# A change to a kernel

A Trainium2 kernel in raw Bass. Each change is traced through the code before it is run; then its result is given, and at the end why.

## The inputs

The reference program's inputs, by name, type and shape:

~~~text
x: float32 [4, 256, 256]
ctx_512: float32 [4, 256, 64]
L0_attn_Wq: float32 [256, 256]
L0_attn_bq: float32 [256]
L0_attn_Bq: float32 [16, 256]
L0_attn_Aq: float32 [256, 16]
L0_attn_Wk: float32 [256, 256]
L0_attn_bk: float32 [256]
L0_attn_Bk: float32 [16, 256]
L0_attn_Ak: float32 [256, 16]
L0_attn_Wv: float32 [256, 256]
L0_attn_bv: float32 [256]
L0_attn_Bv: float32 [16, 256]
L0_attn_Av: float32 [256, 16]
L0_attn_Wo: float32 [256, 256]
L0_attn_bo: float32 [256]
L0_attn_Bo: float32 [16, 256]
L0_attn_Ao: float32 [256, 16]
L0_xattn_Wq: float32 [2048, 256]
L0_xattn_w_kc_q: float32 [16, 128, 192]
L0_xattn_w_kc_kv: float32 [16, 128, 64]
L0_xattn_W_qr: float32 [16, 192, 64]
L0_xattn_W_kr: float32 [16, 64, 64]
L0_xattn_Wo: float32 [256, 2048]
L0_ffn_w_gate: float32 [1024, 256]
L0_ffn_w_up: float32 [1024, 256]
L0_ffn_w_down: float32 [256, 1024]
L0_ffn_ln_weight: float32 [1024]
L1_attn_qkv_w: float32 [768, 256]
L1_attn_qkv_b: float32 [768]
L1_attn_out_w: float32 [256, 256]
L1_attn_out_b: float32 [256]
L1_attn_alibi_slopes: float32 [16]
L1_ffn_gate_w: float32 [8, 256]
L1_ffn_w1: float32 [8, 128, 256]
L1_ffn_w2: float32 [8, 256, 128]
L1_ffn_w3: float32 [8, 128, 256]
L1_ffn_ws1: float32 [128, 256]
L1_ffn_ws2: float32 [256, 128]
L1_ffn_ws3: float32 [128, 256]
~~~

## The kernel

This version passes the check below. Parts that the changes do not touch are left out, as marked.

~~~python
from contextlib import ExitStack
import numpy as np
import concourse.bass as bass
from concourse import mybir
F32 = mybir.dt.float32
BF16 = mybir.dt.bfloat16
U32 = mybir.dt.uint32
ALU = mybir.AluOpType
ACT = mybir.ActivationFunctionType
AX = mybir.AxisListType
P = 128
BATCH, SEQ, DIM = 4, 256, 256
CTX = 64
TOK = BATCH * SEQ
TT = TOK // P
DT = DIM // P
QT = SEQ // P
BANK = 512
HALF = TOK // BANK
# ... lines 20 to 32 left out
        self.sem = sem
# ... lines 34 to 40 left out
        self.nc, self.ctx, self.io = nc, ctx, io
# ... lines 42 to 44 left out
    def counter(self, name):
        if name not in self.counters:
            self.counters[name] = Signal(self.ctx.enter_context(self.nc.semaphore(name)))
        return self.counters[name]
def load_stage(c):
    nc, io = c.nc, c.io
    c.ps = c.ctx.enter_context(nc.psum_tensor("ps", [P, 8, BANK], F32))
    c.x = c.sbuf("x", [P, TT, DIM])
    c.xnT = c.sbuf("xnT", [P, DT, TOK])
    c.ident = c.sbuf("ident", [P, P])
    c.identb = c.sbuf("identb", [P, P], BF16)
    c.qs = c.sbuf("qs", [P, ITEMS, 4, SEQ], BF16)
    c.ks = c.sbuf("ks", [P, ITEMS, 4, SEQ], BF16)
# ... lines 58 to 65 left out
            sp.dma_start(c.ident[:, :], io["ident"]).then_inc(const_in.sem, 16)
# ... lines 67 to 139 left out
    nc, io = c.nc, c.io
# ... lines 141 to 144 left out
    loaded, prod, fold = c.counter("lora_in"), c.counter("lora_prod"), c.counter("lora_fold")
# ... lines 146 to 170 left out
    for k, part in enumerate(((0, 0, 0, 1, 1, 2), (0, 1, 2, 0, 1, 0))[w]):
        sp.dma_start(dst[:, k], parts[:, part, :]).then_inc(stored.sem, 16)
def qkv_stage(c, st, name, wq, wk, wv, bias_io, scr_q, scr_k):
    nc, io = c.nc, c.io
    v = st.enter_context(nc.sbuf_tensor(f"{name}_v", [P, TT, DIM], F32))
    with ExitStack() as tmp:
# ... lines 177 to 186 left out
        with nc.Block() as block:
# ... lines 188 to 199 left out
            def _(pool):
                for g, (w, ot, half) in enumerate(groups):
                    cols = slice(half * BANK, (half + 1) * BANK)
# ... lines 203 to 258 left out
def attention_stage(c, name, hd, shared_k, scale, v, scr_q, scr_k, av_all, alibi=False):
    nc, io = c.nc, c.io
    rows = TERMS * hd
# ... lines 262 to 268 left out
    ST0, AV0, OUT0, EX0 = 2 * ITEMS, ITEMS, 1, 2
    with ExitStack() as st:
        def sb(n, shape, dt=F32):
            return st.enter_context(nc.sbuf_tensor(f"{name}_{n}", shape, dt))
        qs = c.qs
        ks = c.ks[:, :, 0:NK, :]
        vs = sb("vs", [P, ITEMS, QT, NK, SCOLS])
        pt = sb("pt", [P, 2, QT, 4 * SEQ])
        one8 = sb("one8", [P, 4 * QT])
        nm = sb("nm", [P, ITEMS, 4 * QT])
        nms = sb("nms", [P, ITEMS, 2, 4 * QT], BF16)
        mT = sb("mT", [MAXR, ITEMS, P], BF16)
# ... lines 281 to 290 left out
        m_in = [c.counter(f"at_m{i}") for i in range(ITEMS)]
        v_in = c.counter("at_v_in")
        s_done, mx_done = c.counter("at_s"), c.counter("at_mx")
# ... lines 294 to 310 left out
        with nc.Block() as block:
# ... lines 312 to 356 left out
            def _(dve):
# ... lines 358 to 378 left out
                def maximum(it, i, hh):
                    n = it * ITEMS + i
                    dve.wait_ge(s_done.sem, s_done.at(4 * n + hh + 1))
                    dve.tensor_reduce(nm[:, i, QT * hh:QT * hh + QT],
                                      c.ps[:, hh % 2, :].rearrange("p (t k) -> p t k", t=QT),
                                      AX.X, ALU.max, negate=True).then_inc(mx_done.sem, 1)
                def outputs(it, i):
                    n = it * ITEMS + i
                    dve.wait_ge(av_done.sem, av_done.at(AV0 + n + 1))
                    dve.tensor_scalar(av_all[:, i % per_seq, bass.ds(seq_of(it, i) * SEQ, SEQ)],
                                      c.ps[:, 6, 0:SEQ], 1.0, None, ALU.mult).then_inc(out_done.sem, 1)
                def body(it, last):
                    for i in range(ITEMS):
                        for hh in range(4):
                            ahead(maximum, it, i + LAG, last, hh)
                        outputs(it, i)
# ... lines 395 to 400 left out
            def _(act):
                def max_rows(it, i):
                    n = it * ITEMS + i
                    act.wait_ge(tr_done.sem, tr_done.at(n + 1))
                    act.activation(mT[:, i, :], c.ps[0:MAXR, 7, 0:P], ACT.Copy)\
                        .then_inc(mt_done.sem, 1)
                    act.wait_ge(mt_done.sem, mt_done.at(n + 1))
                    act.dma_start(qs[s_rows:P, i, :, :], mT[:, i, :]).then_inc(m_in[i].sem, 16)
                def exponentials(it, i, kt):
                    n = it * ITEMS + i
                    act.wait_ge(av_done.sem, av_done.at(AV0 + n - 1))
                    act.wait_ge(st_done.sem, st_done.at(ST0 + 2 * n + kt + 1))
                    act.activation(pt[:, i % 2, kt, :],
                                   c.ps[:, 2 + 2 * kt:4 + 2 * kt, :].rearrange("p b n -> p (b n)"),
                                   ACT.Exp, scale=scale).then_inc(exp_done.sem, 1)
                def body(it, last):
                    for i in range(ITEMS):
                        ahead(exponentials, it, i + 1, last, 0)
                        ahead(max_rows, it, i + TLAG, last)
                        ahead(exponentials, it, i + 1, last, 1)
# ... lines 421 to 426 left out
            def _(pe):
                def is_first(it, i):
                    return isinstance(it, int) and it == 0 and i == 0
                def scores(it, i, hh):
                    n = it * ITEMS + i
                    kh = 0 if shared_k else hh
                    if hh == 0:
                        pe.wait_ge(in_q[i].sem, in_q[i].at((it + 1) * 32))
                    if not is_first(it, i) or hh > 1:
                        pe.wait_ge(mx_done.sem, mx_done.at(4 * n + hh - 1))
                    if alibi:
                        pe.matmul(c.ps[:, hh % 2, :], c.identb[:, :], maskb[:, 0, :],
                                  start=True, stop=False)
                    for qt in range(QT):
                        mm = pe.matmul(c.ps[:, hh % 2, qt * SEQ:(qt + 1) * SEQ],
                                       qs[0:s_rows, i, hh, qt * P:(qt + 1) * P], ks[0:s_rows, i, kh, :],
                                       start=not alibi, stop=not alibi or qt == QT - 1)
                    mm.then_inc(s_done.sem, 1)
                def max_transpose(it, i):
                    n = it * ITEMS + i
                    if not is_first(it, i):
                        pe.wait_ge(mt_done.sem, mt_done.at(n))
                    pe.wait_ge(nl_done.sem, nl_done.at(n + 1))
                    pe.matmul(c.ps[0:MAXR, 7, 0:P], nms[:, i, :, :].rearrange("p a b -> p (a b)"),
                              c.identb[:, :], start=True, stop=True).then_inc(tr_done.sem, 1)
                def scores_t(it, i, kt):
                    n = it * ITEMS + i
                    if kt == 0:
                        pe.wait_ge(m_in[i].sem, m_in[i].at((it + 1) * 16))
                    pe.wait_ge(exp_done.sem, exp_done.at(EX0 + 2 * n - 1 + kt))
                    for hh in range(0, 4, 2):
                        bank = 2 + 2 * kt + hh // 2
                        if alibi:
                            pe.matmul(c.ps[:, bank, :], c.identb[:, :], maskb[:, 1 + kt, :],
                                      start=True, stop=False)
                        if shared_k:
                            mm = pe.matmul(c.ps[:, bank, :], ks[:, i, 0, kt * P:(kt + 1) * P],
                                           qs[:, i, hh:hh + 2, :].rearrange("p h q -> p (h q)"),
                                           start=True, stop=True)
                        else:
                            for h in range(hh, hh + 2):
                                mm = pe.matmul(c.ps[:, bank, (h % 2) * SEQ:(h % 2 + 1) * SEQ],
                                               ks[:, i, h, kt * P:(kt + 1) * P], qs[:, i, h, :],
                                               start=not alibi, stop=not alibi or h % 2 == 1)
                    mm.then_inc(st_done.sem, 1)
                def product(it, i, kt):
                    n = it * ITEMS + i
                    if kt == 0:
                        pe.wait_ge(v_in.sem, v_in.at(n + 1))
                        pe.wait_ge(out_done.sem, out_done.at(OUT0 + n))
                    pe.wait_ge(exp_done.sem, exp_done.at(EX0 + 2 * n + kt + 1))
                    for hh in range(4):
                        mm = pe.matmul(c.ps[SCOLS * hh:SCOLS * (hh + 1), 6, 0:SEQ],
                                       vs[:, i, kt, 0 if shared_k else hh, :],
                                       pt[:, i % 2, kt, hh * SEQ:(hh + 1) * SEQ],
                                       start=(kt == 0), stop=(kt == QT - 1))
                    if kt == QT - 1:
                        mm.then_inc(av_done.sem, 1)
# ... lines 485 to 494 left out
                def body(it, last):
                    for i in range(ITEMS):
                        ahead(scores, it, i + LAG, last, 0)
                        ahead(scores_t, it, i + 1, last, 0)
                        ahead(scores, it, i + LAG, last, 1)
                        product(it, i, 0)
                        ahead(max_transpose, it, i + TLAG, last)
                        ahead(scores, it, i + LAG, last, 2)
                        product(it, i, 1)
                        ahead(scores, it, i + LAG, last, 3)
                        ahead(scores_t, it, i + 1, last, 1)
# ... lines 506 to 524 left out
def normalise_stage(c, st, name, groups, hd, av_all, wo, bias_io):
    nc, io = c.nc, c.io
    heads = 4 * groups
    nb = groups * P // BANK
    with ExitStack() as tmp:
        def sb(n, shape, dt=F32):
            return tmp.enter_context(nc.sbuf_tensor(f"{name}_{n}", shape, dt))
        rec = sb("rec", [P, TT, heads])
        on = sb("on", [P, TT, heads, hd])
# ... lines 534 to 543 left out
        with nc.Block() as block:
# ... lines 545 to 576 left out
            def _(dve):
# ... lines 578 to 583 left out
                for t in range(TT):
                    dve.wait_ge(tr_done.sem, tr_done.at(t + 1))
                    dve.reciprocal(rec[:, t, :], out_view(t)[:, :, hd:hd + 1].squeeze(2)).then_inc(rec_done.sem, 1)
# ... lines 587 to 599 left out
            if wo is not None:
                @block.sync
                def _(sp):
                    sp.dma_start(bo[:, :], io[bias_io][3:4, :].broadcast_to([P, DIM])).then_inc(bias_in.sem, 16)
                @block.gpsimd
                def _(pool):
                    pool.wait_ge(bias_in.sem, bias_in.at(16))
                    pool.tensor_tensor(c.x[:, :, :], c.x[:, :, :],
                                       bo[:, :].unsqueeze(1).broadcast_to([P, TT, DIM]), ALU.add)\
                        .then_inc(xb_done.sem, 1)
                @block.scalar
                def _(act):
                    for t in range(TT):
                        act.wait_ge(t2_done.sem, t2_done.at(t + 1))
                        act.activation(onT[:, :, t * P:(t + 1) * P],
                                       c.ps[:, 4 + t % 2, 0:DIM].rearrange("p (t n) -> p t n", t=DT),
                                       ACT.Copy).then_inc(onT_done.sem, 1)
        for s in (tr_done, rec_done, on_done, x_done):
            s.done(TT)
        if wo is not None:
# ... lines 620 to 623 left out
PAIRS = 8
HK, DCQ, R = 128, 192, 64
def context_stage(c, st):
    nc, io = c.nc, c.io
    kvr = st.enter_context(nc.sbuf_tensor("m_kvr", [P, TT, CTX], F32))
    kvT = st.enter_context(nc.sbuf_tensor("m_kvT", [P, TOK], F32))
    with ExitStack() as tmp:
        def sb(n, shape, dt=F32):
            return tmp.enter_context(nc.sbuf_tensor(f"mc_{n}", shape, dt))
        raw = sb("raw", [P, TT, CTX])
        rot = sb("rot", [P, TT, CTX])
        tab = sb("tab", [P, 2, QT, CTX])
        t1 = sb("t1", [P, TT, CTX])
        loaded, step, tr = c.counter("mc_in"), c.counter("mc_step"), c.counter("mc_tr")
        half = CTX // 2
        with nc.Block() as block:
            @block.sync
            def _(sp):
# ... lines 642 to 645 left out
                sp.dma_start(tab[:, :, :, :], io["rope_k"]).then_inc(loaded.sem, 16)
            @block.vector
            def _(dve):
                def by_seq(a):
                    return a.rearrange("p (b t) d -> p b (t d)", t=QT)
                def table(k):
                    return tab[:, k, :, :].rearrange("p t d -> p (t d)").unsqueeze(1)\
                        .broadcast_to([P, BATCH, QT * CTX])
                dve.memset(kvT[:, :], 0.0).then_inc(step.sem, 1)
                dve.wait_ge(loaded.sem, 64)
                dve.tensor_tensor(by_seq(t1[:, :, :]), by_seq(raw[:, :, :]), table(0), ALU.mult)\
                    .then_inc(step.sem, 1)
                dve.tensor_tensor(by_seq(rot[:, :, :]), by_seq(rot[:, :, :]), table(1), ALU.mult)\
                    .then_inc(step.sem, 1)
                dve.wait_ge(step.sem, 3)
                dve.tensor_tensor(kvr[:, :, :], t1[:, :, :], rot[:, :, :], ALU.add).then_inc(step.sem, 1)
                dve.wait_ge(tr.sem, 1)
                dve.tensor_copy(kvT[0:CTX, :], c.ps[0:CTX, 0:2, :].rearrange("p b n -> p (b n)"))\
# ... lines 664 to 666 left out
            def _(pe):
                pe.wait_ge(step.sem, 4)
                for t in range(TT):
                    mm = pe.transpose(c.ps[0:CTX, t // 4, (t % 4) * P:(t % 4 + 1) * P], kvr[:, t, :],
                                      c.ident[:, :])
                mm.then_inc(tr.sem, 1)
    return kvr, kvT
def mla_stages(c):
    nc, io = c.nc, c.io
    layer_norm(c, "ln2")
    with ExitStack() as st:
        kvr, kvT = context_stage(c, st)
        def sb(n, shape, dt=F32):
            return st.enter_context(nc.sbuf_tensor(f"m_{n}", shape, dt))
        ctxn = sb("ctxn", [P, PAIRS, TOK])
        nw = sb("nw", [P, PAIRS, DIM])
        with ExitStack() as tmp:
            mla_pairs(c, tmp, kvr, kvT, ctxn, nw)
        y_done, x_done = c.counter("mo_y"), c.counter("mo_x")
        with nc.Block() as block:
            @block.tensor
            def _(pe):
                for t in range(TT):
                    for p in range(PAIRS):
                        mm = pe.matmul(c.ps[:, t, 0:DIM], ctxn[:, p, t * P:(t + 1) * P], nw[:, p, :],
                                       start=(p == 0), stop=(p == PAIRS - 1))
                    mm.then_inc(y_done.sem, 1)
            @block.vector
            def _(dve):
                for t in range(TT):
                    dve.wait_ge(y_done.sem, t + 1)
                    dve.tensor_tensor(c.x[:, t, :], c.ps[:, t, 0:DIM], c.x[:, t, :], ALU.add)\
                        .then_inc(x_done.sem, 1)
                dve.wait_ge(x_done.sem, TT)
def mla_pairs(c, st, kvr, kvT, ctxn, nw):
    nc, io = c.nc, c.io
    def sb(n, shape, dt=F32):
        return st.enter_context(nc.sbuf_tensor(f"mp_{n}", shape, dt))
    wq2, wkq = sb("wq2", [P, 2, DIM]), sb("wkq", [P, 2, DCQ])
    wr = sb("wr", [P, 2, 3, 2 * R])
    wkr = sb("wkr", [P, 2 * R])
    wkv, wo = sb("wkv", [P, 2, CTX]), sb("wo", [P, 2, DIM])
    tab = sb("tab", [P, 2, 3, SEQ])
    mp = sb("mp", [P, DT, 2 * DCQ])
    qcs = sb("qcs", [P, HALF, 3, 2, BANK])
# ... lines 712 to 749 stand in the diff
                sp.dma_start(wq2[:, :, :], io["m_wq"][p]).then_inc(w_a.sem, 16)
                sp.dma_start(wkq[:, :, :], io["m_wkq"][p]).then_inc(w_a.sem, 16)
            def load_r(p):
                sp.dma_start(wr[:, :, :, :], io["m_wr"][p]).then_inc(w_r.sem, 16)
            def load_n(p):
                sp.dma_start(wkv[:, :, :], io["m_wkv"][p]).then_inc(w_n.sem, 16)
# ... lines 756 to 767 stand in the diff
                sp.wait_ge(n_done.sem, it * 1)
                load_n(bass.ds(it, 1))
                sp.wait_ge(stt.sem, it * 4)
                for h in range(2):
# ... lines 772 to 778 stand in the diff
                pool.memset(ks[m_row(h), h, :], 1.0).then_inc(prep.sem, 1)
# ... lines 780 to 953 stand in the diff
    wb = st.enter_context(nc.sbuf_tensor("f_wb", [P, 3, DT * FFN], BF16))
    mean = st.enter_context(nc.sbuf_tensor("f_mean", [P, 3], F32))
    with ExitStack() as tmp:
        def sb(n, shape, dt=F32):
            return tmp.enter_context(nc.sbuf_tensor(f"fw_{n}", shape, dt))
        w = sb("w", [P, 3, DT * FFN])
        junk = sb("junk", [P, DT * FFN])
        asum, inv, ones = sb("asum", [P, 3]), sb("inv", [P, 3]), sb("ones", [P, P])
        w_in = [c.counter(f"fw_in{k}") for k in range(3)]
        summed, total, step, q = c.counter("fw_sum"), c.counter("fw_total"), c.counter("fw_step"), c.counter("fw_q")
        with nc.Block() as block:
            @block.sync
            def _(sp):
                for k in range(3):
                    sp.dma_start(w[:, k, :], io["f_w"][k]).then_inc(w_in[k].sem, 16)
            @block.scalar
            def _(act):
                for k in range(3):
                    act.wait_ge(w_in[k].sem, 16)
                    if k:
                        act.wait_ge(summed.sem, k)
                    act.activation(junk[:, :], w[:, k, :], ACT.Abs, accum_out=asum[:, k:k + 1])\
                        .then_inc(summed.sem, 1)
            @block.tensor
            def _(pe):
                pe.wait_ge(step.sem, 1)
                pe.wait_ge(summed.sem, 3)
                pe.matmul(c.ps[:, 0, 0:3], ones[:, :], asum[:, :], start=True, stop=True)\
                    .then_inc(total.sem, 1)
            @block.vector
            def _(dve):
                dve.memset(ones[:, :], 1.0).then_inc(step.sem, 1)
                dve.wait_ge(total.sem, 1)
                dve.tensor_scalar(mean[:, :], c.ps[:, 0, 0:3], 1.0 / (FFN * DIM), QUANT_EPS, ALU.mult, ALU.max)\
                    .then_inc(step.sem, 1)
                dve.wait_ge(step.sem, 2)
                dve.reciprocal(inv[:, :], mean[:, :]).then_inc(step.sem, 1)
                dve.wait_ge(step.sem, 3)
                for k in range(3):
                    dve.tensor_scalar(w[:, k, :], w[:, k, :], inv[:, k:k + 1], ROUND, ALU.mult, ALU.add)\
# ... lines 994 to 1003 left out
def quantise(dve, tile, scale, out, sig, first, n):
    dve.tensor_scalar(tile, tile, scale, INT8_MAX, ALU.mult, ALU.min).then_inc(sig.sem, 1)
# ... lines 1006 to 1009 left out
def ffn_stages(c):
    nc, io = c.nc, c.io
    with ExitStack() as st:
        wb, mean = ternary_weights(c, st)
        layer_norm(c, "ln3", want_t=False)
        def sb(n, shape, dt=F32):
            return st.enter_context(nc.sbuf_tensor(f"f_{n}", shape, dt))
# ... lines 1017 to 1019 left out
        xqT = sb("xqT", [P, DT, TOK], BF16)
        h = sb("h", [P, TT, FFN])
        sg = sb("sg", [P, 2, FFN])
        a_s, q_s, tr, ev = c.counter("f_a"), c.counter("f_q"), c.counter("f_tr"), c.counter("f_ev")
# ... lines 1024 to 1028 left out
        with nc.Block() as block:
            @block.vector
            def _(dve):
                dve.tensor_reduce(amax[:, :], c.xn[:, :, :], AX.X, ALU.max, apply_absolute_value=True)\
# ... lines 1033 to 1036 left out
                dve.reciprocal(qsc[:, :], amax[:, :]).then_inc(a_s.sem, 1)
                dve.wait_ge(a_s.sem, 3)
                dve.tensor_scalar(qsc[:, :], qsc[:, :], INT8_MAX, None, ALU.mult).then_inc(a_s.sem, 1)
                for k in range(2):
                    dve.tensor_scalar(deq[:, k, :], amax[:, :], mean[:, k:k + 1], 1.0 / INT8_MAX,
                                      ALU.mult, ALU.mult).then_inc(a_s.sem, 1)
# ... lines 1043 to 1045 left out
                for t in range(TT):
                    dve.wait_ge(silu.sem, t + 1)
                    b = 4 * (t % 2) + 2
                    dve.scalar_tensor_tensor(h[:, t, :], c.ps[:, b:b + 2, :].rearrange("p b n -> p (b n)"),
                                             deq[:, 1, t:t + 1], sg[:, t % 2, :], ALU.mult, ALU.mult)\
                        .then_inc(hd.sem, 1)
            @block.tensor
            def _(pe):
# ... lines 1054 to 1058 left out
                mm.then_inc(tr.sem, 1)
# ... lines 1060 to 1071 left out
            def _(act):
                act.wait_ge(tr.sem, 1)
                for dt in range(DT):
                    act.activation(xqT[:, dt, :], bank16(dt), ACT.Copy).then_inc(ev.sem, 1)
                for t in range(TT):
# ... lines 1077 to 1080 left out
                    act.activation(sg[:, t % 2, :], c.ps[:, b:b + 2, :].rearrange("p b n -> p (b n)"),
                                   ACT.Silu, scale=deq[:, 0, t:t + 1]).then_inc(silu.sem, 1)
        with ExitStack() as tmp:
            def sb2(n, shape, dt=F32):
                return tmp.enter_context(nc.sbuf_tensor(f"f2_{n}", shape, dt))
# ... lines 1086 to 1096 left out
            with nc.Block() as block:
                @block.sync
                def _(sp):
                    sp.dma_start(lnw[:, :], io["f_ln"].broadcast_to([P, FFN])).then_inc(lnw_in.sem, 16)
# ... lines 1101 to 1116 left out
                def _(dve):
# ... lines 1118 to 1121 left out
                    dve.reciprocal(rstd[:, :], rstd[:, :]).then_inc(r_s.sem, 1)
# ... lines 1123 to 1172 left out
def layer1_attentions(c, stages):
    nc, io = c.nc, c.io
    with ExitStack() as st:
        with ExitStack() as own:
# ... lines 1177 to 1187 left out
            av = own.enter_context(nc.sbuf_tensor("a1_av", [P, 4, TOK], F32))
# ... lines 1189 to 1193 left out
        with ExitStack() as own:
            v = own.enter_context(nc.sbuf_tensor("x1_v", [P, TT, CTX], F32))
            split_context(c, v)
            av = own.enter_context(nc.sbuf_tensor("x1_av", [P, 8, TOK], F32))
            attention_stage(c, "x1", 8, True, 8.0 ** -0.5, v, c.scr_xq, c.scr_xk, av)
            normalise_stage(c, own, "x1n", 8, 8, av, None, None)
def split_context(c, v):
    nc, io = c.nc, c.io
    with ExitStack() as tmp:
        def sb(n, shape, dt=F32):
            return tmp.enter_context(nc.sbuf_tensor(f"xs_{n}", shape, dt))
# ... lines 1205 to 1207 left out
        v_in, tr, k_s, qh, q_r, q_m, ql, stored, cleared = (
# ... lines 1209 to 1211 left out
        with nc.Block() as block:
# ... lines 1213 to 1222 left out
            def _(pool):
                for k, (tile, first) in enumerate(((c.qs[:, :, :, :], 0), (c.ks[:, :, 0:1, :], 0),
                                                   (c.qs[:, :, :, :], 96), (c.ks[:, :, 0:1, :], 96))):
                    rows = slice(0, 96) if first == 0 else slice(96, P - 2)
# ... lines 1227 to 1260 left out
def moe_stages(c):
    nc, io = c.nc, c.io
    layer_norm(c, "ln6")
    NX = EXPERTS + 1
    with ExitStack() as st:
        def sb(n, shape, dt=F32):
            return st.enter_context(nc.sbuf_tensor(f"x_{n}", shape, dt))
# ... lines 1268 to 1344 left out
        with nc.Block() as block:
# ... lines 1346 to 1356 left out
            def _(dve):
                dve.sem_inc(down.sem, D0)
                with dve.Fori(0, NX // BUF) as it:
                    for k in range(2 * BUF):
                        b, half = k // 2, k % 2
                        n = it * (2 * BUF) + k
                        cols = slice(half * BANK, (half + 1) * BANK)
# ... lines 1364 to 1385 left out
            def _(pool):
                with pool.Fori(0, NX // BUF) as it:
                    for k in range(2 * BUF):
                        b, half = k // 2, k % 2
                        n = it * (2 * BUF) + k
                        cols = slice(half * BANK, (half + 1) * BANK)
# ... lines 1392 to 1438 left out
def build_program(nc, io, out):
    with ExitStack() as ctx:
# ... lines 1441 to 1450 left out
        with ExitStack() as st:
            wT = lora_fold(c, st, None)
            v = qkv_stage(c, st, "a0", wT[:, 0], wT[:, 1], wT[:, 2], "L0_bias", c.scr_q, c.scr_k)
            av = st.enter_context(nc.sbuf_tensor("a0_av", [P, 4, TOK], F32))
# ... lines 1455 to 1465 left out
def _constants():
# ... lines 1467 to 1474 left out
    def rope(length, dim):
        inv = (np.float32(1.0) / np.float32(10000.0) ** (np.arange(0, dim, 2, dtype=np.float32) / np.float32(dim)))
# ... lines 1477 to 1481 left out
    rope_q = np.stack([np.concatenate([t.T, t.T]).reshape(3, P, SEQ) for t in (cos_q, sin_moved)])
# ... lines 1483 to 1486 left out
    return dict(ident=np.eye(P, dtype=np.float32), masks=masks, pos=pos,
                rope_q=rope_q.transpose(2, 0, 1, 3), rope_k=rope_k.transpose(2, 0, 1, 3))
def _columns(rows):
    return rows.reshape(len(rows), DT, P).transpose(2, 0, 1)
def _layout(inputs):
# ... lines 1492 to 1494 left out
    io = {
        "x": c(a["x"].reshape(TOK, DIM)),
        "ident": k["ident"], "masks": c(k["masks"]), "pos": c(k["pos"]),
        "L0_WT": np.stack([a[f"L0_attn_W{n}"].T for n in "qkvo"]),
        "L0_B": np.stack([a[f"L0_attn_B{n}"] for n in "qkvo"]),
        "L0_AT": np.stack([a[f"L0_attn_A{n}"].T for n in "qkvo"]),
# ... lines 1501 to 1505 left out
    wr = np.zeros((PAIRS, 2, 2 * DCQ, 2, R), np.float32)
    for h in range(2):
        for cs, moved in enumerate((wqr, np.roll(wqr, -(DCQ // 2), 1))):
            wr[:, cs, h * DCQ:(h + 1) * DCQ, h] = moved[h::2]
    wkr = np.zeros((PAIRS, P, 2, R), np.float32)
    for h in range(2):
        wkr[:, 0:CTX, h] = a["L0_xattn_W_kr"][h::2]
    pairs = lambda w, r: w.reshape(PAIRS, 2, P, r).transpose(0, 2, 1, 3)
# ... lines 1514 to 1542 left out
    io = {n: nc.dram_tensor(f"in_{n}", v.shape, mybir.dt.from_np(v.dtype), kind="ExternalInput").ap()
          for n, v in arrays.items()}
# ... lines 1545 to 1548 left out
~~~

## The check

Each version is built for the chip and then run in the instruction-level simulator with its race detector on. The run must end, and the outputs must be finite and agree with the reference within bounds. A version can fail by a data race, a semaphore race, a deadlock, NaN or inf, wrong values, a read of memory that it has not written, or a refusal by the build. The simulator fills memory that was never written with NaN and refuses most reads of bytes that still belong to an earlier tile.

## Change 1, to the kernel above

~~~diff
--- before.py
+++ after.py
@@ -712,38 +712,41 @@
     qa = sb("qa", [P, 2, TOK])
     ks = sb("ks", [P, 2, TOK])
     zero = sb("zero", [1, TOK])
-    nm = sb("nm", [P, 2, BATCH, QT])
-    MR = 2 * BATCH * QT
-    mT = sb("mT", [MR, P])
+    nm = sb("nm", [P, HALF, 2, BATCH // HALF, QT])
+    MR = 2 * BATCH // HALF * QT
+    mT = sb("mT", [MR, HALF, P])
     pt = sb("pt", [P, 2, 2, QT, SEQ])
     ones = sb("ones", [P, R])
-    cr, sm = sb("cr", [P, TOK]), sb("sm", [P, TOK])
-    lns = sb("lns", [P, TOK])
+    inv = sb("inv", [P, 2, SEQ])
     tab_in, prep = c.counter("mp_tab"), c.counter("mp_prep")
     w_a, w_k, w_r, w_n = (c.counter("mp_wa"), c.counter("mp_wk"), c.counter("mp_wr"), c.counter("mp_wn"))
     kr, k_ev = c.counter("mp_kr"), c.counter("mp_k_ev")
     a_done, mp_done = c.counter("mp_a"), c.counter("mp_mp")
     qb, rope, qr = c.counter("mp_qb"), c.counter("mp_rope"), c.counter("mp_qr")
-    q_ev, q_ev2, z_in, m_in = (c.counter("mp_q_ev"), c.counter("mp_q_ev2"), c.counter("mp_z_in"),
-                               c.counter("mp_m_in"))
+    q_ev, q_ev2, z_in = c.counter("mp_q_ev"), c.counter("mp_q_ev2"), c.counter("mp_z_in")
+    m_in = [c.counter(f"mp_m_in{half}") for half in range(HALF)]
     s_done, mx = c.counter("mp_s"), c.counter("mp_mx")
     tr, mt = c.counter("mp_tr"), c.counter("mp_mt")
     n_done, nw_done = c.counter("mp_n"), c.counter("mp_nw")
-    stt, ex, av, out = c.counter("mp_st"), c.counter("mp_ex"), c.counter("mp_av"), c.counter("mp_out")
-    ln_done, inv_done, cn = c.counter("mp_ln"), c.counter("mp_inv"), c.counter("mp_cn")
-    OUT0, CN0, Z0 = 1, 1, 1
+    stt, ex, av = c.counter("mp_st"), c.counter("mp_ex"), c.counter("mp_av")
+    inv_done, out = c.counter("mp_inv"), c.counter("mp_out")
+    OUT0, Z0 = 2, 1
     TILE_ORDER = (1, 0, 2)
     QB_BANKS = (2, 3, 0, 1)
+    S_BANKS = (0, 1, 0, 1, 2, 3, 0, 1)
     def rows(h):
         return slice(R * h, R * h + R)
     def m_row(h):
         return slice(R * (1 - h), R * (1 - h) + 1)
     def half_cols(half):
         return slice(half * BANK, (half + 1) * BANK)
+    def pairs(engine, body):
+        with engine.Fori(0, PAIRS - 1) as it:
+            body(it, False)
+        body(PAIRS - 1, True)
     with nc.Block() as block:
         @block.sync
         def _(sp):
-            sp.dma_start(tab[:, :, :, :], io["rope_q"]).then_inc(tab_in.sem, 16)
             def load_k(p):
                 sp.dma_start(wkr[:, :], io["m_wkr"][p]).then_inc(w_k.sem, 16)
             def load_a(p):
@@ -756,12 +759,13 @@
                 sp.dma_start(wo[:, :, :], io["m_wo"][p]).then_inc(w_n.sem, 16)
             load_k(0)
             load_a(0)
+            sp.dma_start(tab[:, :, :, :], io["rope_q"]).then_inc(tab_in.sem, 16)
             load_r(0)
             load_n(0)
             with sp.Fori(1, PAIRS) as it:
                 sp.wait_ge(kr.sem, it * 2)
                 load_k(bass.ds(it, 1))
-                sp.wait_ge(a_done.sem, it * 2)
+                sp.wait_ge(a_done.sem, it * 1)
                 load_a(bass.ds(it, 1))
                 sp.wait_ge(qr.sem, it * 2)
                 load_r(bass.ds(it, 1))
@@ -772,7 +776,7 @@
                     sp.dma_start(qa[m_row(h), h, :], zero[:, :]).then_inc(z_in.sem, 16)
         @block.gpsimd
         def _(pool):
-            for tile, value in ((qa[:, :, :], 0.0), (ks[:, :, :], 0.0), (ones[:, :], 1.0), (zero[:, :], 0.0)):
+            for tile, value in ((ks[:, :, :], 0.0), (qa[:, :, :], 0.0), (ones[:, :], 1.0), (zero[:, :], 0.0)):
                 pool.memset(tile, value).then_inc(prep.sem, 1)
             pool.wait_ge(prep.sem, 4)
             for h in range(2):
@@ -780,174 +784,227 @@
             pool.wait_ge(prep.sem, 6)
         @block.vector
         def _(dve):
+            def rotate(it, k):
+                half, tile = k // 3, TILE_ORDER[k % 3]
+                dve.wait_ge(qb.sem, it * 6 + (k + 1))
+                for cs in range(2):
+                    dve.tensor_tensor(
+                        qcs[:, half, tile, cs, :].rearrange("p (b q) -> p b q", q=SEQ),
+                        c.ps[:, QB_BANKS[k % 4], :].rearrange("p (b q) -> p b q", q=SEQ),
+                        tab[:, cs, tile, :].unsqueeze(1).broadcast_to([P, 2, SEQ]), ALU.mult)\
+                        .then_inc(rope.sem, 1)
+            def queries(it, half):
+                dve.wait_ge(qr.sem, it * 2 + (half + 1))
+                dve.tensor_copy(qa[rows(1), 1, half_cols(half)], c.ps[rows(1), 4 + half, :])\
+                    .then_inc(q_ev2.sem, 1)
+            def maximum(it, k):
+                b, h = k // 2, k % 2
+                dve.wait_ge(s_done.sem, it * 8 + (k + 1))
+                dve.tensor_reduce(nm[:, b // 2, h, b % 2, :],
+                                  c.ps[:, S_BANKS[k], :].rearrange("p (t k) -> p t k", t=QT),
+                                  AX.X, ALU.max, negate=True).then_inc(mx.sem, 1)
+            def outputs(it, b):
+                dve.wait_ge(av.sem, it * 4 + (b + 1))
+                cols = slice(b * SEQ, (b + 1) * SEQ)
+                dve.reciprocal(inv[:, b % 2, :], c.ps[:, 6 + b % 2, SEQ:2 * SEQ]).then_inc(inv_done.sem, 1)
+                dve.wait_ge(inv_done.sem, it * 4 + (b + 1))
+                dve.tensor_tensor(ctxn[:, bass.ds(it, 1), cols].squeeze(1), c.ps[:, 6 + b % 2, 0:SEQ],
+                                  inv[:, b % 2, :], ALU.mult).then_inc(out.sem, 1)
+            def body(it, last):
+                for k in range(5):
+                    rotate(it, k)
+                queries(it, 0)
+                rotate(it, 5)
+                for k in range(4):
+                    maximum(it, k)
+                queries(it, 1)
+                for k in range(4, 8):
+                    maximum(it, k)
+                dve.wait_ge(n_done.sem, it + 1)
+                dve.tensor_scalar(nw[:, bass.ds(it, 1), :].squeeze(1), c.ps[:, 5, 0:DIM], 1.0, None, ALU.mult)\
+                    .then_inc(nw_done.sem, 1)
+                for b in range(BATCH):
+                    outputs(it, b)
             dve.sem_inc(out.sem, OUT0)
-            dve.sem_inc(cn.sem, CN0)
             dve.sem_inc(z_in.sem, Z0)
             dve.wait_ge(tab_in.sem, 16)
             dve.wait_ge(prep.sem, 6)
-            with dve.Fori(0, PAIRS) as it:
-                dve.wait_ge(a_done.sem, it * 2 + 2)
-                dve.tensor_copy(mp[:, 1, :], c.ps[:, 1, 0:2 * DCQ]).then_inc(mp_done.sem, 1)
-                for k in range(6):
-                    half, tile = k // 3, TILE_ORDER[k % 3]
-                    dve.wait_ge(qb.sem, it * 6 + (k + 1))
-                    for cs in range(2):
-                        dve.tensor_tensor(
-                            qcs[:, half, tile, cs, :].rearrange("p (b q) -> p b q", q=SEQ),
-                            c.ps[:, QB_BANKS[k % 4], :].rearrange("p (b q) -> p b q", q=SEQ),
-                            tab[:, cs, tile, :].unsqueeze(1).broadcast_to([P, 2, SEQ]), ALU.mult)\
-                            .then_inc(rope.sem, 1)
-                for half in range(HALF):
-                    dve.wait_ge(qr.sem, it * 2 + (half + 1))
-                    dve.tensor_copy(qa[rows(1), 1, half_cols(half)], c.ps[rows(1), 4 + half, :])\
-                        .then_inc(q_ev2.sem, 1)
-                for k in range(8):
-                    dve.wait_ge(s_done.sem, it * 8 + (k + 1))
-                    dve.tensor_reduce(nm[:, k % 2, k // 2, :],
-                                      c.ps[:, k % 2, :].rearrange("p (t k) -> p t k", t=QT),
-                                      AX.X, ALU.max, negate=True).then_inc(mx.sem, 1)
-                dve.wait_ge(n_done.sem, it + 1)
-                dve.tensor_scalar(nw[:, bass.ds(it, 1), :].squeeze(1), c.ps[:, 5, 0:DIM], 1.0, None, ALU.mult)\
-                    .then_inc(nw_done.sem, 1)
-                dve.wait_ge(cn.sem, it + CN0)
-                for b in range(BATCH):
-                    dve.wait_ge(av.sem, it * 4 + (b + 1))
-                    dve.tensor_copy(cr[:, b * SEQ:(b + 1) * SEQ], c.ps[:, 6, 0:SEQ]).then_inc(out.sem, 1)
-                    dve.tensor_copy(sm[:, b * SEQ:(b + 1) * SEQ], c.ps[:, 6, SEQ:2 * SEQ]).then_inc(out.sem, 1)
-                dve.wait_ge(out.sem, it * 8 + (OUT0 + 8))
-                dve.wait_ge(inv_done.sem, it + 1)
-                dve.tensor_tensor(ctxn[:, bass.ds(it, 1), :].squeeze(1), cr[:, :], sm[:, :], ALU.mult)\
-                    .then_inc(cn.sem, 1)
+            pairs(dve, body)
         @block.scalar
         def _(act):
+            def keys(p):
+                for half in range(HALF):
+                    act.wait_ge(kr.sem, p * 2 + (half + 1))
+                    for h in range(2):
+                        act.activation(ks[rows(h), h, half_cols(half)], c.ps[rows(h), half, :], ACT.Copy)\
+                            .then_inc(k_ev.sem, 1)
+            def folded(p):
+                act.wait_ge(a_done.sem, p + 1)
+                act.activation(mp[:, :, :], c.ps[:, 0:2, 0:2 * DCQ], ACT.Copy).then_inc(mp_done.sem, 1)
+            def queries(it, half):
+                act.wait_ge(qr.sem, it * 2 + (half + 1))
+                act.activation(qa[rows(0), 0, half_cols(half)], c.ps[rows(0), 4 + half, :], ACT.Copy)\
+                    .then_inc(q_ev.sem, 1)
+            def max_rows(it, half):
+                act.wait_ge(tr.sem, it * 2 + (half + 1))
+                act.activation(mT[:, half, :], c.ps[0:MR, 7, 0:P], ACT.Copy).then_inc(mt.sem, 1)
+                act.wait_ge(mt.sem, it * 2 + (half + 1))
+                for h in range(2):
+                    act.dma_start(qa[m_row(h), h, half_cols(half)], mT[h * MR // 2:(h + 1) * MR // 2, half, :])\
+                        .then_inc(m_in[half].sem, 16)
+            def exponentials(it, b):
+                act.wait_ge(stt.sem, it * 4 + (b + 1))
+                if b >= 2:
+                    act.wait_ge(av.sem, it * 4 + (b - 1))
+                act.activation(pt[:, b % 2, :, :, :].rearrange("p h t q -> p (h t q)"),
+                               c.ps[:, 2 + 2 * (b % 2):4 + 2 * (b % 2), :].rearrange("p b n -> p (b n)"),
+                               ACT.Exp).then_inc(ex.sem, 1)
+            def body(it, last):
+                queries(it, 0)
+                queries(it, 1)
+                max_rows(it, 0)
+                exponentials(it, 0)
+                max_rows(it, 1)
+                exponentials(it, 1)
+                if not last:
+                    folded(it + 1)
+                exponentials(it, 2)
+                exponentials(it, 3)
+                if not last:
+                    keys(it + 1)
+            folded(0)
             act.wait_ge(prep.sem, 6)
-            with act.Fori(0, PAIRS) as it:
-                for half in range(HALF):
-                    act.wait_ge(kr.sem, it * 2 + (half + 1))
-                    for h in range(2):
-                        act.activation(ks[rows(h), h, half_cols(half)], c.ps[rows(h), 6 + half, :], ACT.Copy)\
-                            .then_inc(k_ev.sem, 1)
-                act.wait_ge(a_done.sem, it * 2 + 1)
-                act.activation(mp[:, 0, :], c.ps[:, 0, 0:2 * DCQ], ACT.Copy).then_inc(mp_done.sem, 1)
-                for half in range(HALF):
-                    act.wait_ge(qr.sem, it * 2 + (half + 1))
-                    act.activation(qa[rows(0), 0, half_cols(half)], c.ps[rows(0), 4 + half, :], ACT.Copy)\
-                        .then_inc(q_ev.sem, 1)
-                act.wait_ge(tr.sem, it + 1)
-                act.activation(mT[:, :], c.ps[0:MR, 7, 0:P], ACT.Copy).then_inc(mt.sem, 1)
-                act.wait_ge(mt.sem, it + 1)
-                for h in range(2):
-                    act.dma_start(qa[m_row(h), h, :], mT[h * MR // 2:(h + 1) * MR // 2, :]).then_inc(m_in.sem, 16)
-                for b in range(BATCH):
-                    act.wait_ge(stt.sem, it * 4 + (b + 1))
-                    if b >= 2:
-                        act.wait_ge(av.sem, it * 4 + (b - 1))
-                    act.activation(pt[:, b % 2, :, :, :].rearrange("p h t q -> p (h t q)"),
-                                   c.ps[:, 2 + 2 * (b % 2):4 + 2 * (b % 2), :].rearrange("p b n -> p (b n)"),
-                                   ACT.Exp).then_inc(ex.sem, 1)
-                act.wait_ge(out.sem, it * 8 + (OUT0 + 8))
-                act.activation(lns[:, :], sm[:, :], ACT.Ln).then_inc(ln_done.sem, 1)
-                act.wait_ge(ln_done.sem, it + 1)
-                act.activation(sm[:, :], lns[:, :], ACT.Exp, scale=-1.0).then_inc(inv_done.sem, 1)
+            keys(0)
+            pairs(act, body)
         @block.tensor
         def _(pe):
-            pe.wait_ge(prep.sem, 6)
-            with pe.Fori(0, PAIRS) as it:
-                pe.wait_ge(w_k.sem, it * 16 + 16)
-                pe.wait_ge(out.sem, it * 8 + OUT0)
+            def keys(p):
+                pe.wait_ge(w_k.sem, p * 16 + 16)
+                pe.wait_ge(mp_done.sem, p + 1)
                 for half in range(HALF):
-                    pe.matmul(c.ps[:, 6 + half, :], wkr[:, :], kvT[:, half_cols(half)],
+                    pe.matmul(c.ps[:, half, :], wkr[:, :], kvT[:, half_cols(half)],
                               start=True, stop=True).then_inc(kr.sem, 1)
-                pe.wait_ge(w_a.sem, it * 32 + 32)
+            def fold(p):
+                pe.wait_ge(w_a.sem, p * 32 + 32)
                 for dt in range(DT):
                     for h in range(2):
                         mm = pe.matmul(c.ps[:, dt, h * DCQ:(h + 1) * DCQ], wq2[:, h, dt * P:(dt + 1) * P],
                                        wkq[:, h, :], start=True, stop=True)
-                    mm.then_inc(a_done.sem, 1)
-                def packed(k):
-                    half, tile = k // 3, TILE_ORDER[k % 3]
-                    if k == 0:
-                        pe.wait_ge(mp_done.sem, it * 2 + 2)
-                    if k >= 4:
-                        pe.wait_ge(rope.sem, it * 12 + 2 * (k - 3))
-                    for dt in range(DT):
-                        mm = pe.matmul(c.ps[:, QB_BANKS[k % 4], :], mp[:, dt, tile * P:(tile + 1) * P],
-                                       c.xnT[:, dt, half_cols(half)], start=(dt == 0), stop=(dt == DT - 1))
-                    mm.then_inc(qb.sem, 1)
-                def scored_both(half):
-                    pe.wait_ge(rope.sem, it * 12 + (6 * half + 2))
-                    for cs in range(2):
-                        pe.matmul(c.ps[:, 4 + half, :], wr[:, cs, 1, :], qcs[:, half, 1, cs, :],
-                                  start=(cs == 0), stop=False, skip_group_check=True)
-                def scored_own(half):
-                    pe.wait_ge(rope.sem, it * 12 + (6 * half + 6))
-                    for cs in range(2):
-                        for h, tile in ((0, 0), (1, 2)):
-                            mm = pe.matmul(c.ps[rows(h), 4 + half, :], wr[:, cs, tile, rows(h)],
-                                           qcs[:, half, tile, cs, :], start=False, stop=(cs == 1),
-                                           skip_group_check=True)
-                    mm.then_inc(qr.sem, 1)
-                pe.wait_ge(w_r.sem, it * 16 + 16)
-                for k in range(4):
-                    packed(k)
-                scored_both(0)
-                packed(4)
-                scored_own(0)
-                packed(5)
-                scored_both(1)
-                scored_own(1)
-                pe.wait_ge(k_ev.sem, it * 4 + 4)
-                pe.wait_ge(q_ev.sem, it * 2 + 2)
-                pe.wait_ge(q_ev2.sem, it * 2 + 2)
-                pe.wait_ge(z_in.sem, it * 32 + Z0)
-                for k in range(8):
-                    b, h = k // 2, k % 2
-                    if k >= 2:
-                        pe.wait_ge(mx.sem, it * 8 + (k - 1))
-                    else:
-                        pe.wait_ge(rope.sem, it * 12 + 12)
-                    keys = ks[:, h, b * SEQ:(b + 1) * SEQ]
-                    for qt in range(QT):
-                        q0 = b * SEQ + qt * P
-                        mm = pe.matmul(c.ps[:, k % 2, qt * SEQ:(qt + 1) * SEQ], qa[:, h, q0:q0 + P], keys,
-                                       start=True, stop=True)
-                    mm.then_inc(s_done.sem, 1)
+                mm.then_inc(a_done.sem, 1)
+            def packed(it, k):
+                half, tile = k // 3, TILE_ORDER[k % 3]
+                if k == 0:
+                    pe.wait_ge(mp_done.sem, it + 1)
+                if k == 2:
+                    pe.wait_ge(k_ev.sem, it * 4 + 4)
+                if k >= 4:
+                    pe.wait_ge(rope.sem, it * 12 + 2 * (k - 3))
+                for dt in range(DT):
+                    mm = pe.matmul(c.ps[:, QB_BANKS[k % 4], :], mp[:, dt, tile * P:(tile + 1) * P],
+                                   c.xnT[:, dt, half_cols(half)], start=(dt == 0), stop=(dt == DT - 1))
+                mm.then_inc(qb.sem, 1)
+            def scored_both(it, half):
+                pe.wait_ge(rope.sem, it * 12 + (6 * half + 2))
+                for cs in range(2):
+                    pe.matmul(c.ps[:, 4 + half, :], wr[:, cs, 1, :], qcs[:, half, 1, cs, :],
+                              start=(cs == 0), stop=False, skip_group_check=True)
+            def scored_own(it, half):
+                pe.wait_ge(rope.sem, it * 12 + (6 * half + 6))
+                for cs in range(2):
+                    for h, tile in ((0, 0), (1, 2)):
+                        mm = pe.matmul(c.ps[rows(h), 4 + half, :], wr[:, cs, tile, rows(h)],
+                                       qcs[:, half, tile, cs, :], start=False, stop=(cs == 1),
+                                       skip_group_check=True)
+                mm.then_inc(qr.sem, 1)
+            def scores(it, k):
+                b, h = k // 2, k % 2
+                if k == 0:
+                    pe.wait_ge(rope.sem, it * 12 + 8)
+                    pe.wait_ge(z_in.sem, it * 32 + Z0)
+                if k % 4 == 0:
+                    pe.wait_ge(q_ev.sem, it * 2 + (k // 4 + 1))
+                    pe.wait_ge(q_ev2.sem, it * 2 + (k // 4 + 1))
+                if k in (2, 3):
+                    pe.wait_ge(mx.sem, it * 8 + (k - 1))
+                if k in (6, 7):
+                    pe.wait_ge(mx.sem, it * 8 + (k - 3))
+                for qt in range(QT):
+                    q0 = b * SEQ + qt * P
+                    mm = pe.matmul(c.ps[:, S_BANKS[k], qt * SEQ:(qt + 1) * SEQ], qa[:, h, q0:q0 + P],
+                                   ks[:, h, b * SEQ:(b + 1) * SEQ], start=True, stop=True)
+                mm.then_inc(s_done.sem, 1)
+            def max_transpose(it, half):
+                pe.wait_ge(mx.sem, it * 8 + 4 * (half + 1))
+                if half == 0:
+                    pe.wait_ge(out.sem, it * 4 + OUT0)
+                else:
+                    pe.wait_ge(mt.sem, it * 2 + 1)
+                pe.transpose(c.ps[0:MR, 7, 0:P], nm[:, half, :, :, :].rearrange("p h b t -> p (h b t)"),
+                             c.ident[:, :]).then_inc(tr.sem, 1)
+            def output_weight(it):
                 pe.wait_ge(w_n.sem, it * 32 + 32)
                 for h in range(2):
                     mm = pe.matmul(c.ps[rows(h), 5, 0:DIM], wkv[:, h, :], wo[:, h, :], start=True, stop=True)
                 mm.then_inc(n_done.sem, 1)
-                pe.wait_ge(mx.sem, it * 8 + 8)
-                pe.transpose(c.ps[0:MR, 7, 0:P], nm[:, :, :, :].rearrange("p h b t -> p (h b t)"),
-                             c.ident[:, :]).then_inc(tr.sem, 1)
-                pe.wait_ge(m_in.sem, it * 32 + 32)
-                def scores_t(b):
-                    if b == 1:
-                        pe.wait_ge(nw_done.sem, it + 1)
-                    if b >= 2:
-                        pe.wait_ge(ex.sem, it * 4 + (b - 1))
-                    for h in range(2):
-                        bank = 2 + 2 * (b % 2) + h
-                        queries = slice(b * SEQ, (b + 1) * SEQ)
-                        for kt in range(QT):
-                            keys = ks[:, h, b * SEQ + kt * P:b * SEQ + (kt + 1) * P]
-                            dst = c.ps[:, bank, kt * SEQ:(kt + 1) * SEQ]
-                            mm = pe.matmul(dst, keys, qa[:, h, queries], start=True, stop=True)
-                    mm.then_inc(stt.sem, 1)
-                def product(b):
-                    pe.wait_ge(ex.sem, it * 4 + (b + 1))
-                    pe.wait_ge(out.sem, it * 8 + (OUT0 + 2 * b))
-                    for cols, lhs in ((slice(0, SEQ), None), (slice(SEQ, 2 * SEQ), ones)):
-                        for kt in range(QT):
-                            for h in range(2):
-                                w = kvr[:, b * QT + kt, :] if lhs is None else ones[:, :]
-                                mm = pe.matmul(c.ps[rows(h), 6, cols], w, pt[:, b % 2, h, kt, :],
-                                               start=(kt == 0), stop=(kt == QT - 1))
-                    mm.then_inc(av.sem, 1)
-                scores_t(0)
-                for b in range(1, BATCH):
-                    scores_t(b)
-                    product(b - 1)
-                product(BATCH - 1)
+            def scores_t(it, b):
+                if b % 2 == 0:
+                    pe.wait_ge(m_in[b // 2].sem, it * 32 + 32)
+                if b == 0:
+                    pe.wait_ge(mx.sem, it * 8 + 6)
+                if b == 1:
+                    pe.wait_ge(nw_done.sem, it + 1)
+                if b >= 2:
+                    pe.wait_ge(ex.sem, it * 4 + (b - 1))
+                for h in range(2):
+                    for kt in range(QT):
+                        mm = pe.matmul(c.ps[:, 2 + 2 * (b % 2) + h, kt * SEQ:(kt + 1) * SEQ],
+                                       ks[:, h, b * SEQ + kt * P:b * SEQ + (kt + 1) * P],
+                                       qa[:, h, b * SEQ:(b + 1) * SEQ], start=True, stop=True)
+                mm.then_inc(stt.sem, 1)
+            def product(it, b):
+                pe.wait_ge(ex.sem, it * 4 + (b + 1))
+                pe.wait_ge(out.sem, it * 4 + (OUT0 - 1 + b))
+                if b == 1:
+                    pe.wait_ge(mt.sem, it * 2 + 2)
+                for part in range(2):
+                    for kt in range(QT):
+                        for h in range(2):
+                            mm = pe.matmul(c.ps[rows(h), 6 + b % 2, part * SEQ:(part + 1) * SEQ],
+                                           (kvr[:, b * QT + kt, :], ones[:, :])[part], pt[:, b % 2, h, kt, :],
+                                           start=(kt == 0), stop=(kt == QT - 1))
+                mm.then_inc(av.sem, 1)
+            def body(it, last):
+                for k in range(4):
+                    packed(it, k)
+                scored_both(it, 0)
+                packed(it, 4)
+                scored_own(it, 0)
+                packed(it, 5)
+                for k in range(4):
+                    scores(it, k)
+                scored_both(it, 1)
+                scored_own(it, 1)
+                max_transpose(it, 0)
+                for k in range(4, 8):
+                    scores(it, k)
+                output_weight(it)
+                scores_t(it, 0)
+                max_transpose(it, 1)
+                scores_t(it, 1)
+                product(it, 0)
+                if not last:
+                    fold(it + 1)
+                scores_t(it, 2)
+                product(it, 1)
+                scores_t(it, 3)
+                if not last:
+                    keys(it + 1)
+                product(it, 2)
+                product(it, 3)
+            pe.wait_ge(prep.sem, 6)
+            fold(0)
+            keys(0)
+            pairs(pe, body)
 FT = FFN // P
 def ternary_weights(c, st):
     nc, io = c.nc, c.io
~~~

### Trace

1. The hunks in order.
   - Allocations: `nm` gains a HALF dimension, MR goes from 16 to 8, and `mT` becomes [8, HALF, 128]. `cr`, `sm` and `lns` (4 KiB per partition each) go and `inv` (2 KiB) arrives, so space shrinks.
   - Counters: `m_in` becomes a list of two, `ln_done` and `cn` go, OUT0 becomes 2, and `S_BANKS` and `pairs` are new.
   - Sync: `tab` loads after `load_a(0)`, and the `a_done` wait becomes `it * 1`.
   - Pool: memset order of `ks` and `qa` is swapped.
   - Vector: functions `rotate`, `queries`, `maximum`, `outputs`. Division is now a reciprocal and a product, with banks 6 and 7 alternating.
   - Scalar: `keys` reads banks 0,1 (was 6,7), `folded` copies both `mp` halves, `max_rows` works per half, the Ln/Exp pair goes.
   - Tensor: `keys` and `fold` run one pair ahead, the transpose is split in two, and the order of scores is changed.

2. Banks 0,1. In pair `it` the writers are `packed` k=2,3, then scores k=0..3, then scores k=6,7, then `fold(it+1)`, then `keys(it+1)`.
   - `packed` k=2 waits `k_ev >= it*4+4`, so all four key copies are done.
   - Scores k=0 waits `rope >= it*12+8`, which covers rotations 0 to 3.
   - k=2,3 wait mx 1 and 2, k=6,7 wait mx 3 and 4, each the previous maximum of that bank.
   - `fold` follows `max_transpose(it, 1)`, which waited mx 8.
   - `keys` waits `mp_done >= p+1`.

   All ordered.

3. Banks 2,3. `packed` k=4,5 wait rope 2 and 4. Scores k=4,5 follow `scored_own(it, 1)`, which waited rope 12, so rotations 4 and 5 have been read. `scores_t(it, 0)` waits mx 6, covering maxima 4 and 5. `scores_t(it, 2)` waits ex 1. The next pair's `packed` 0,1 follow `product(it, 3)`, which waited ex 4. Closed by those values.

4. Banks 4,5. `output_weight` writes bank 5 after scores k=4 waited `q_ev` and `q_ev2` at it*2+2, so both query copies are out. `scores_t(it, 1)` waits `nw_done`, and b=3 waits ex 2. The next `scored_both` follows ex 4. Ordered.

5. Banks 6,7. Can a product overwrite a bank still being divided?
   - `dve.sem_inc(out.sem, OUT0)` gives 2, so `out >= it*4 + 1 + b` means it*4+b-1 real outputs. For b=2 in pair 0 that is one, namely output 0, the last reader of bank 6. For b=0 in pair 1 it is three, namely output 2 of pair 0.
   - `max_transpose(it, 0)` needs it*4 real outputs, so bank 7 is free, the half-1 transpose waits `mt` it*2+1, and `product(it, 1)` waits it*2+2.

   Ordered.

6. `inv`. The reciprocal is followed by `dve.wait_ge(inv_done.sem, it * 4 + (b + 1))`, needed because the Trainium skill (VectorE page) says the drain does not make a same-engine read-after-write safe. Rewriting `inv[:, b % 2]` at b=2 needs av 3, product 2 needs one real output, so output 0 has finished reading. The tensor_tensor has one PSUM input and one SBUF input, which is legal.

7. `nm`, `mT`, `qa`. The rows of the transpose are h, b%2, t: 2*2*2 = 8 = MR. For h=1 the DMA takes rows 4:8, 4*128 = 512 elements, into `half_cols(half)`, 512 elements. The half-0 DMA follows tr 1, after scores 0..3; scores 4..7 read only columns 512 to 1023. `scores_t` waits `m_in[0]` at b=0 and `m_in[1]` at b=2 for it*32+32, the full sum of two DMAs. The zero row of the next pair waits `stt >= it*4`. Closed.

8. Deadlock over the order of queues, pair 0.
   - PE: packed 0..3, `scored_both(0)`, packed 4, `scored_own(0)`, packed 5, scores 0..3.
   - DVE: rotations 0..4, `queries(0)`, rotation 5, maxima 0..3, `queries(1)`. Scores 0 needs `q_ev2` 1, issued before rotation 5; packed 5 is issued before scores 0.
   - ACT: `exponentials(it, 0)` needs stt 1, issued before `max_transpose(it, 1)`; `folded(it+1)` stands before exponentials 2, and PE's `keys(it+1)` needs it after `scores_t(it, 3)`, which needs only ex 2.
   - Sync iteration 1 needs kr 2, a_done 1, both from pair 0's start, so `load_k(1)` and `load_a(1)` arrive before PE asks.

   No cycle.

9. Waits of the removed tensor block, one by one.
   - `w_k`: now in `keys`. `w_a`: now in `fold`. `w_n`: now in `output_weight`. `k_ev`, `q_ev`, `q_ev2`, `z_in`, `nw_done`: all present.
   - `pe.wait_ge(w_r.sem, it * 16 + 16)`, which stood before the packed calls: where is it now? `scored_both` opens with `pe.wait_ge(rope.sem, it * 12 + (6 * half + 2))`, `scored_own` with the rope wait at 6*half+6. `packed` waits mp_done, k_ev and rope. `body` has no wait, and the prelude has only prep 6. No line of the new code waits on `w_r`; it is only incremented by `load_r`.

10. Does anything else order the load of `wr` before its read? The reads are `wr[:, cs, 1, :]` in `scored_both(it, 0)` and `wr[:, cs, tile, rows(h)]` in `scored_own`. In pair 0 the preceding waits are prep, w_a, mp_done, w_k, k_ev and rope; rope follows `tab_in` 16. All those loads are issued before `load_r(0)` on the sync queue, so none of their counts shows that `wr` has landed. In pair 1, `load_r(1)` is issued once qr reaches 2, in the middle of pair 0, and `scored_both(1, 0)` again waits only for rope 14. The first wait on a later load, `w_n`, comes after the reads. So write and read of `wr` are unordered in all eight pairs. The other direction is ordered by `sp.wait_ge(qr.sem, it * 2)`.

11. Remaining places. The `ks` rows rewritten by `keys(it+1)` follow kr, issued after `scores_t(it, 3)`, and matmuls complete in order. `mp` rewritten by `folded(it+1)` follows a_done, issued after all packed of pair `it`. `pt` at b=0 follows stt, after `product(it-1, 3)`. The two `prep` memsets swapped still reach 4 before the row fills. No second fault found.

12. Weighing. The missing `w_r` wait leaves the DMA write of `wr` and the matmul read unordered on every schedule. Whether the first read finds unwritten bytes depends on timing: `load_r(0)` is issued early, and fold, keys, packing and rotation come between, so the data has probably landed; in pair 1 much of pair 0 lies between. Wrong values or NaN are therefore less likely than a report from the race detector. The forecast is a data race on `wr` between the sync queue's load and the tensor engine's first scored matmul.

Verdict before the run: it fails with a data race (chance of passing: 4 in 100).

### Result

The version failed with a data race.

~~~text
RaceCondition: Single-core race (core 0)
READ(mp_wr) without proper synchronization with prior op WRITE(mp_wr) that updates mp_wr to 16, but this READ only waited on mp_wr >= 0. The prior op is SDMA packets on HWDGE queue of SP (qSPDynamicHW) engines 0,1,2,3,4,5,6,7,8,9,10,11,12,13,14,15 (#75 on engine 0).
Prior Instruction I-2013 :  SP DMACopy out=[dt.float32@mp_wr_set:[[768, 128], [1, 768]]] in=[dt.float32@in_m_wr_set:[[768, 128], [1, 768]]] queue=qSPDynamicHW mode=Copy oob_is_err=True cce_op=AluOpType.bypass single_packet=False ant_dge_precooked=True  update:S[mp_wr]+=16
Current Instruction I-2409 :  PE Matmult wait:S[mp_rope]>=R[PE_tmp_2406] out=[dt.float32@ps_set+2048:[[4096, 128], [1, 512]]] in=[dt.float32@mp_qcs_set+1024:[[6144, 128], [1, 512]], dt.float32@mp_wr_set+128:[[768, 128], [1, 128]]] start_tensor_calc=True stop_tensor_calc=False tile_size=(128, 128) tile_position=(0, 0) 
~~~

## Trying a fix

Steps 9 and 10 found this fault. The READ is the first matmul of `scored_both`, the WRITE is `load_r` on the SP queue, and "mp_wr >= 0" is the `w_r` wait that the tensor block lost. A repair must wait for `it * 16 + 16` before `scored_both(it, 0)`; the start of `body` keeps its old place.

~~~diff
--- before.py
+++ after.py
@@ -975,4 +975,5 @@
                 mm.then_inc(av.sem, 1)
             def body(it, last):
+                pe.wait_ge(w_r.sem, it * 16 + 16)
                 for k in range(4):
                     packed(it, k)
~~~

Each pair loads `wr` once with 16, so `it * 16 + 16` counts exactly the load of that pair, in the loop and in the last call. The wait cannot deadlock: `load_r` for the next pair needs `qr` at `it * 2`, `kr` and `a_done`, all issued before the next body. No space changes. The risk is a second race that the first one hid, most likely in the rewritten bank or row order, which the trace found closed. Chance of passing: 82 in 100.

The patched version passed the check.

The run confirms the patch in the simulator, where no second fault showed; it was not run on a chip. It cures the fault, since each pair now waits for its own load of `wr`. It gives up an overlap: `packed` 0 to 3 do not read `wr`, yet stand behind its load, while a wait at the head of `scored_both(it, 0)` would leave them free.

## Why change 1 failed

The deciding rule is on the Trainium skill's DMA page: the ordering a kernel author has is the completion semaphore, and a DMA's data has landed once its full count has arrived. Before the change, `pe.wait_ge(w_r.sem, it * 16 + 16)` ahead of the `packed` calls gave that order. On a chip nothing orders the matmul after the load either; a late load would give stale weights, or in pair 0 whatever SBUF held. How often is not run.

The trace in hindsight. Step 9 decided it, by going through waits of the removed block and finding `w_r` nowhere; step 10 showed that no other wait covers the load. One sentence of step 10 is false: `w_n` is not the first wait on a later DMA in pairs 1 to 7. There `scores(it, 0)` waits on `z_in`, whose copies sync issues after `load_r(it)`, and that wait stands before the half-1 reads of `wr`. The conclusion of step 10 holds, because the half-0 reads come earlier. Recounted, the counts of step 5 and the row and column sizes of step 7 hold. The patched version's passing run agrees with the closings of steps 2 to 8 and 11 in the simulator, with one reserve: its wait stands at the head of `body`, so `packed` 0 to 3 ran under more order than the trace assumed. Step 12's remark that the data "has probably landed" stays an estimate, not run.

To carry over. When a loop body is split into functions so that its parts can run a pair ahead, list every wait of the old body and find each in the new one; after each load, give a DMA-loaded operand a wait on its own semaphore's full count before the first read, made by the reading engine or by an engine that the reader then waits for.
